# A change to a kernel

A Trainium2 kernel in raw Bass. Each change is traced through the code before it is run; then its result is given, and at the end why.

## The inputs

From the reference program:

~~~python
kernel_name = 'mk_decoder_postln_d1_seqx_r8_25d5a0'
~~~

The reference program's inputs, by name, type and shape:

~~~text
x: float32 [32, 128, 128]
ctx_1024: float32 [32, 128, 128]
L0_attn_Wq: float32 [128, 128]
L0_attn_bq: float32 [128]
L0_attn_Wk: float32 [128, 128]
L0_attn_bk: float32 [128]
L0_attn_Wv: float32 [128, 128]
L0_attn_bv: float32 [128]
L0_xattn_Wq: float32 [128, 128]
L0_xattn_Wk: float32 [128, 128]
L0_xattn_Wv: float32 [128, 128]
L0_xattn_Wo: float32 [128, 128]
L0_ffn_gate_w: float32 [8, 128]
L0_ffn_gate_b: float32 [8]
L0_ffn_w1: float32 [8, 128, 256]
L0_ffn_b1: float32 [8, 256]
L0_ffn_w2: float32 [8, 256, 128]
L0_ffn_b2: float32 [8, 128]
~~~

## The kernel

This version passes the check below. Parts that the changes do not touch are left out, as marked.

~~~python
import concourse.bass as bass
from concourse import mybir
from contextlib import ExitStack
F32 = mybir.dt.float32
BF16 = mybir.dt.bfloat16
F32R = mybir.dt.float32r
ALU = mybir.AluOpType
ACT = mybir.ActivationFunctionType
AX = mybir.AxisListType.X
P = 128
EPS = 1e-5
MASKED = -1e30
LOWEST = -3e38
def decoder_layer(nc, x, x_t, ctx_t, w_qkv, b_qkv, xwq_t, xwk_t, xwv_t, xwo_t, gate_t, gate_b, w1, b1, w2, b2, out):
    NB, S, D = x.shape
    E, _, HID = w1.shape
    GB = 2
    T = GB * S
    NG = NB // GB
    NH, DH = 16, 8
    NJ = NH // 2
    QUADS = NH // 4
    UNITS = GB * QUADS
    LAG = 2
    SCALE = float(DH) ** -0.5
    NHB = HID // P
    K_OUT = 32
    Q_PART = [0, 0, 0, 1, 1, 2]
    K_PART = [0, 1, 2, 0, 1, 0]
    TERMS = len(Q_PART)
    PAIR = 2 * DH
    M_ROW = TERMS * PAIR
    NMR = NJ * GB
    N_FILLS = 9
    assert D == P and S == P and NHB == 2 and M_ROW + 6 <= P
    with ExitStack() as ctx:
        def sb(name, shape, dt=F32):
            return ctx.enter_context(nc.sbuf_tensor(name, shape, dt))
        def sem(name):
            return ctx.enter_context(nc.semaphore(name))
# ... lines 41 to 98 left out
        r2 = sb("r2", [P, GB, D])
        x2 = sb("x2", [P, GB, D])
        x2T = sb("x2T", [P, T])
        x2_hi = sb("x2_hi", [P, T], F32R)
# ... lines 103 to 107 left out
        chosen = sb("chosen", [P, GB, E])
        lsh = sb("lsh", [P, GB, E])
        eg = sb("eg", [P, GB, E])
        gsum = sb("gsum", [P, GB])
        grec = sb("grec", [P, GB])
        gmul = sb("gmul", [P, GB, E])
        gates = sb("gates", [P, GB, P])
        gT = sb("gT", [P, GB, S])
        hs = sb("hs", [P, 2, NHB, T])
        acc = sb("acc", [P, 2, GB, D])
        o_s = sb("o_s", [P, GB, D])
        stats = [sb(f"stats{n}", [P, GB, 6]) for n in range(3)]
        mv = [sb(f"mv{n}", [P, GB, 2]) for n in range(3)]
        veps = [sb(f"veps{n}", [P, GB]) for n in range(3)]
        rstd = [sb(f"rstd{n}", [P, GB]) for n in range(3)]
        W = [ctx.enter_context(nc.psum_tensor(f"W{n}", [P, 512], F32)) for n in range(5)]
        HB = [ctx.enter_context(nc.psum_tensor(f"HB{n}", [P, 512], F32)) for n in range(2)]
        YB = ctx.enter_context(nc.psum_tensor("YB", [P, 512], F32))
        const_step, dve_set, consts_ready = sem("const_step"), sem("dve_set"), sem("consts_ready")
        bias_in, bias_step, bias_ready = sem("bias_in"), sem("bias_step"), sem("bias_ready")
        attn_w_in, xattn_w_in, expert_w_in = sem("attn_w_in"), sem("xattn_w_in"), sem("expert_w_in")
        w1_hi_done, w1_lo_done = sem("w1_hi_done"), sem("w1_lo_done")
        x_in, xT_in, cT_in, q_in, k_in, m_in = (sem(n) for n in ("x_in", "xT_in", "cT_in", "q_in", "k_in", "m_in"))
        gateb_in_stores = sem("gateb_in_stores")
        qkv_ps, mk_ps, eqT_ps, gh_ps, r_ps, attn_ps = (sem(n) for n in ("qkv_ps", "mk_ps", "eqT_ps", "gh_ps", "r_ps", "attn_ps"))
        x1T_ps, kq_ps, v_ps = (sem(n) for n in ("x1T_ps", "kq_ps", "v_ps"))
        s_ps, mT_ps, st_ps, av_ps, oo_ps, onT_ps, y_ps = (sem(n) for n in ("s_ps", "mT_ps", "st_ps", "av_ps", "oo_ps", "onT_ps", "y_ps"))
        x2T_ps, lg_ps, gT_ps, b2_ps, h_ps, ye_ps = (sem(n) for n in ("x2T_ps", "lg_ps", "gT_ps", "b2_ps", "h_ps", "ye_ps"))
        e_done, mk_done, eqT_done, r_done, x1T_done = (sem(n) for n in ("e_done", "mk_done", "eqT_done", "r_done", "x1T_done"))
        p1_done, p2_done, exp_done, oT_done, onT_done, mT_done = (sem(n) for n in ("p1_done", "p2_done", "exp_done", "oT_done", "onT_done", "mT_done"))
        x2T_done, x2_hi_done, eg_done, gT_done, h_done = (sem(n) for n in ("x2T_done", "x2_hi_done", "eg_done", "gT_done", "h_done"))
        nmax_done, rs1_done, kn_done, kv_done, gh_done, r1_done, x1_done = (
            sem(n) for n in ("nmax_done", "rs1_done", "kn_done", "kv_done", "gh_done", "r1_done", "x1_done"))
        vaug_done, rest_done, p3_done, q_zb_done, nm_done, nm_step = (
            sem(n) for n in ("vaug_done", "rest_done", "p3_done", "q_zb_done", "nm_done", "nm_step"))
        rden_done, on_done, r2_done, x2_done, x2_lo_done = (sem(n) for n in ("rden_done", "on_done", "r2_done", "x2_done", "x2_lo_done"))
        lg_done, top_step, sum_step, gates_done, acc0_done = (sem(n) for n in ("lg_done", "top_step", "sum_step", "gates_done", "acc0_done"))
        acc_done, o_done = sem("acc_done"), sem("o_done")
        stats_done = [sem(f"stats{n}_done") for n in range(3)]
        mv_done = [sem(f"mv{n}_done") for n in range(3)]
        sel_done = sem("sel_done")
        veps_done = [sem(f"veps{n}_done") for n in range(3)]
        rstd_done = [sem(f"rstd{n}_done") for n in range(3)]
        def wait(eng, s, value):
            if not (isinstance(value, int) and value <= 0):
                eng.wait_ge(s, value)
        def hold(eng, s, value):
            at_least = value if isinstance(value, int) else eng.snap(eng.to_reg(value))
            eng.wait_ge(consts_ready, 1)
            eng.wait_ge(s, at_least)
        def waits(eng, *pairs):
            known = [(s, v if isinstance(v, int) else eng.snap(eng.to_reg(v))) for s, v in pairs]
            for s, v in known:
                wait(eng, s, v)
        def turn(t, par, do):
            def run(step, back, *more):
                if not isinstance(t, int) or 0 <= t - back < NG:
                    do(step, t - back, (par + back) % 2, *more)
            run("project", 0)
            run("score_maxima", 1, 0)
            run("score_maxima", 1, 1)
            run("transpose_x2", 2)
            run("feature_maxima", 0)
            run("score_maxima", 1, 2)
            run("split_x2", 2)
            run("load_next", -1)
            run("score_maxima", 1, 3)
            run("gate_logits", 2)
            run("score_maxima", 1, 4)
            run("hidden", 2, 0)
            run("top_two", 2)
            run("score_maxima", 1, 5)
            run("hidden", 2, 1)
            run("normalise_k", 0)
            run("weigh", 2)
            run("keep_k", 0)
            run("score_maxima", 1, 6)
            run("gates", 2)
            run("expert_out", 2, 0)
            run("score_maxima", 1, 7)
            run("hidden", 2, 2)
            run("transpose_gates", 2)
            run("landmarks", 0)
            run("split_maxima", 1)
            run("send_maxima", 1)
            run("gate_bias", 2)
            run("gather", 2, 0)
            run("key_products", 0)
            run("project_k", 0)
            run("first_part", 0, 0)
            run("moments_out", 3)
            run("expert_out", 2, 1)
            run("gather", 2, 1)
            run("combine_products", 0)
            run("other_parts", 0, 0)
            run("norm_out", 3)
            run("hidden", 2, 3)
            run("self_output", 0)
            run("load_next_x", -1)
            run("attend", 1, 0)
            run("expert_out", 2, 2)
            run("attend", 1, 1)
            run("gather", 2, 2)
            run("norm_x1", 0)
            run("hidden", 2, 4)
            run("attend", 1, 2)
            run("expert_out", 2, 3)
            run("gather", 2, 3)
            run("attend", 1, 3)
            run("transpose_x1", 0)
            run("hidden", 2, 5)
            run("attend", 1, 4)
            run("project_q", 0)
            run("expert_out", 2, 4)
            run("first_part", 0, 1)
            run("gather", 2, 4)
            run("attend", 1, 5)
            run("collect", 1, 0)
            run("other_parts", 0, 1)
            run("hidden", 2, 6)
            run("attend", 1, 6)
            run("normalise", 1, 0)
            run("expert_out", 2, 5)
            run("gather", 2, 5)
            run("attend", 1, 7)
            run("transpose_on", 1, 0)
            run("attend", 1, 8)
            run("project_v", 0)
            run("cross_output", 1, 0)
            run("attend", 1, 9)
            run("collect", 1, 1)
            run("spread_q", 0, 0)
            run("hidden", 2, 7)
            run("normalise", 1, 1)
            run("keep_v", 0)
            run("expert_out", 2, 6)
            run("gather", 2, 6)
            run("transpose_on", 1, 1)
            run("spread_q", 0, 1)
            run("expert_out", 2, 7)
            run("cross_output", 1, 1)
            run("moments_x2", 1)
            run("gather", 2, 7)
            run("norm_x2", 1)
        LOOP = (3, NG - 1)
        def pipeline(eng, do):
            for t in range(LOOP[0]):
                turn(t, t % 2, do)
            with eng.Fori(LOOP[0], LOOP[1] - 1, 2) as t:
                turn(t, LOOP[0] % 2, do)
                turn(t + 1, (LOOP[0] + 1) % 2, do)
            for t in range(LOOP[1], NG + 3):
                turn(t, t % 2, do)
        assert (LOOP[1] - LOOP[0]) % 2 == 0
        block = ctx.enter_context(nc.Block())
        @block.sync
        def _(sp):
            def load_tokens_t(g):
                wait(sp, qkv_ps, g * GB)
                sp.dma_start(xT_s[:, :], x_t[:, bass.ds(g * T, T)]).then_inc(xT_in, 16)
            def load_tokens(g):
                wait(sp, r1_done, g * GB)
                sp.dma_start(x_s[:, :, :], x[bass.ds(g * GB, GB), :, :].rearrange("b s d -> s b d")).then_inc(x_in, 16)
            def load_context(g):
                waits(sp, (v_ps, g), (kq_ps, 2 * g))
                sp.dma_start(cT_s[:, :], ctx_t[:, bass.ds(g * T, T)]).then_inc(cT_in, 16)
            def do(step, g, par, *more):
                if step == "send_maxima":
                    sp.wait_ge(mT_done, g + 1)
                    for n in range(2):
                        sp.dma_start(q_zb[M_ROW + 3 * n:M_ROW + 3 * n + 3, n, :, :, :].rearrange("p j b s -> p (j b s)"),
                                     mT[3 * NMR * n:3 * NMR * (n + 1), :]).then_inc(m_in, 16)
                elif step == "load_next" and not (isinstance(g, int) and g == 0):
                    load_tokens_t(g)
                elif step == "load_next_x" and not (isinstance(g, int) and g == 0):
                    load_tokens(g)
                elif step == "first_part":
                    q = more[0]
                    if q:
                        waits(sp, (q_zb_done, 2 * g), (p1_done, 2 * g + 2))
                    else:
                        waits(sp, (st_ps, UNITS * (g - 1)), (p1_done, 2 * g + 1))
                    for part, done in ((0, None), (1, p2_done), (2, p3_done)):
                        if done:
                            sp.wait_ge(done, 2 * g + 1 + q)
                        for n in range(TERMS):
                            rows = slice(PAIR * n, PAIR * n + PAIR)
                            if (Q_PART if q else K_PART)[n] == part:
                                dst = q_dn[rows, :, :, :] if q else k_dn[rows, par, :, :, :]
                                sp.dma_start(dst.rearrange("d j b s -> d j (b s)"), parts[:, q, part, :]).then_inc(q_in if q else k_in, 16)
                elif step == "project_v" and not (isinstance(g, int) and g == NG - 1):
                    load_context(g + 1)
# ... lines 300 to 316 left out
        def _(pool):
# ... lines 318 to 323 left out
            for m in (ident, ident_b):
                pool.affine_select(out=m[:, :], in_=m[:, :], compare_op=ALU.not_equal, fill=1.0, base=0,
                                   pattern=[[-1, P]], channel_multiplier=1).then_inc(const_step, 1)
            pv = pairs[:, :].rearrange("p (j w) -> p j w", w=2)
            pool.affine_select(out=pv, in_=pv, compare_op=ALU.is_ge, fill=0.0, base=0,
                               pattern=[[-2, P // 2], [0, 2]], channel_multiplier=1).then_inc(const_step, 1)
            pool.affine_select(out=mask4[:, :, :], in_=mask4[:, :, :], compare_op=ALU.is_ge, fill=MASKED, base=0,
                               pattern=[[0, 4], [-1, S]], channel_multiplier=1).then_inc(const_step, 1)
            pool.affine_select(out=m_tmp[:, :], in_=m_tmp[:, :], compare_op=ALU.is_ge, fill=0.0,
                               base=-M_ROW, pattern=[[0, 1]], channel_multiplier=1).then_inc(const_step, 1)
            pool.affine_select(out=par_tmp[:, :], in_=par_tmp[:, :], compare_op=ALU.is_ge, fill=0.0,
                               base=0, pattern=[[-PAIR, P // PAIR]], channel_multiplier=1).then_inc(const_step, 1)
            pool.wait_ge(const_step, 14)
            pool.affine_select(out=pv, in_=pv, compare_op=ALU.is_ge, fill=0.0, base=1,
                               pattern=[[2, P // 2], [0, 2]], channel_multiplier=-1).then_inc(const_step, 1)
            pool.affine_select(out=m_tmp[:, :], in_=m_tmp[:, :], compare_op=ALU.is_ge, fill=0.0,
                               base=M_ROW + 5, pattern=[[0, 1]], channel_multiplier=-1).then_inc(const_step, 1)
            pool.affine_select(out=par_tmp[:, :], in_=par_tmp[:, :], compare_op=ALU.is_ge, fill=0.0,
                               base=DH - 1, pattern=[[PAIR, P // PAIR]], channel_multiplier=-1).then_inc(const_step, 1)
            def inverse_deviation(g, n):
                pool.wait_ge(mv_done[n], g + 1)
                pool.tensor_tensor(veps[n][:, :], mv[n][:, :, 1], eps_s[:, :], ALU.add).then_inc(veps_done[n], 1)
                pool.wait_ge(veps_done[n], g + 1)
                pool.tensor_tensor(rstd[n][:, :], veps[n][:, :], mhalf[:, :], ALU.pow).then_inc(rstd_done[n], 1)
            def do(step, g, par, *more):
                if step == "self_output":
                    inverse_deviation(g, 0)
                elif step == "attend":
                    for u in [more[0] - 1] if 1 <= more[0] <= UNITS else []:
                        hold(pool, exp_done, UNITS * g + u + 1)
                        pool.affine_select(out=at[:, u % 3, :, :], in_=at[:, u % 3, :, :], compare_op=ALU.is_ge, fill=0.0,
                                           base=0, pattern=[[0, 4], [1, S]], channel_multiplier=-1).then_inc(sel_done, 1)
                elif step == "moments_x2":
                    inverse_deviation(g, 1)
                elif step == "moments_out":
                    inverse_deviation(g, 2)
                elif step == "norm_out":
                    hold(pool, o_done, GB * (g + 1))
                    pool.dma_start(out[bass.ds(g * GB, GB), :, :].rearrange("b s d -> s b d"), o_s[:, :, :]).then_inc(gateb_in_stores, 16)
            pipeline(pool, do)
            pool.wait_ge(gateb_in_stores, 16 * (NG + 1))
        @block.scalar
        def _(act):
            def do(step, g, par, *more):
                if step == "hidden":
                    e = more[0]
                    act.wait_ge(h_ps, E * g + e + 1)
                    for n in range(NHB):
                        act.activation(hs[:, e % 2, n, :], HB[e % 2][:, n * T:n * T + T], ACT.Relu, bias=b1_s[:, e, n:n + 1]).then_inc(h_done, 1)
                elif step == "feature_maxima":
                    for b in range(GB):
                        act.wait_ge(nmax_done, GB * g + b + 1)
                        if b == 0:
                            wait(act, eqT_ps, g)
                            wait(act, kv_done, GB * g)
                            wait(act, x1_done, GB * g)
                        for n in range(2):
                            act.activation(eqk[:, b, n, :], W[4 - b][:, n * D:n * D + D], ACT.Exp, bias=nmax1[:, b, n:n + 1],
                                           accum_out=sum1[:, b, n:n + 1]).then_inc(e_done, 1)
                elif step == "transpose_gates":
                    act.wait_ge(gT_ps, g + 1)
                    act.activation(gT[:, :, :], W[2][:, 0:T].rearrange("p (b s) -> p b s", b=GB), ACT.Copy).then_inc(gT_done, 1)
                elif step == "weigh":
                    act.wait_ge(top_step, 7 * g + 6)
                    act.activation(eg[:, :, :], lsh[:, :, :], ACT.Exp).then_inc(eg_done, 1)
                elif step == "keep_k":
                    for b in range(GB):
                        act.wait_ge(rs1_done, GB * g + b + 1)
                        act.activation(kn[:, b, :], eqk[:, b, 1, :], ACT.Copy, scale=rs1[:, b, 1:2]).then_inc(kn_done, 1)
                elif step == "landmarks":
                    act.wait_ge(eqT_ps, g + 1)
                    act.activation(eqT[:, :], W[0][:, 0:T], ACT.Copy).then_inc(eqT_done, 1)
                    act.wait_ge(mk_ps, g + 1)
                    act.activation(mkkv[:, :, 0, :], W[1][:, 0:T].rearrange("p (b d) -> p b d", b=GB), ACT.Copy).then_inc(mk_done, 1)
                elif step == "send_maxima":
                    act.wait_ge(mT_ps, g + 1)
                    act.activation(mT[:, :], W[3][0:2 * 3 * NMR, 0:S // 2].bitcast(BF16), ACT.Copy).then_inc(mT_done, 1)
                elif step == "key_products":
                    act.wait_ge(gh_ps, g + 1)
# ... lines 403 to 406 left out
                elif step == "transpose_x1":
                    act.wait_ge(x1T_ps, g + 1)
                    act.activation(x1T[:, :], W[4][:, 0:T], ACT.Copy).then_inc(x1T_done, 1)
                elif step == "first_part":
                    q = more[0]
                    act.wait_ge(kq_ps, 2 * g + 1 + q)
                    wait(act, q_in if q else k_in, 16 * TERMS * g)
                    act.activation(parts[:, q, 0, :], W[4][:, T * q:T * q + T], ACT.Copy).then_inc(p1_done, 1)
                elif step == "other_parts":
# ... lines 416 to 418 left out
                elif step == "attend":
                    for u in more if more[0] < UNITS else []:
                        act.wait_ge(st_ps, UNITS * g + u + 1)
                        wait(act, av_ps, UNITS * g + u - 2)
                        act.activation(at[:, u % 3, :, :], W[u % 2][:, :].rearrange("p (h s) -> p h s", h=4),
                                       ACT.Exp, scale=SCALE).then_inc(exp_done, 1)
# ... lines 425 to 432 left out
                elif step == "keep_v":
                    wait(act, av_ps, UNITS * g)
                    act.wait_ge(v_ps, g + 1)
                    act.activation(vaug[:, :, :, 0:DH], W[0][:, 0:T].rearrange("p (b h d) -> p b h d", b=GB, h=NH), ACT.Copy).then_inc(vaug_done, 1)
# ... lines 437 to 445 left out
        def _(pe):
            mm = nc.tensor.matmul
            def do(step, g, par, *more):
                first = isinstance(g, int) and g == 0
                if step == "gate_logits":
                    pe.wait_ge(x2T_done, g + 1)
                    wait(pe, acc_done, GB * E * g)
                    for b in range(GB):
                        last = mm(YB[:, b * P:b * P + P], x2T[:, b * S:b * S + S], gate_s[:, :], start=True, stop=True)
                    last.then_inc(lg_ps, 1)
                elif step == "hidden":
# ... lines 457 to 466 left out
                    last.then_inc(h_ps, 1)
                elif step == "expert_out":
                    e = more[0]
                    pe.wait_ge(h_done, NHB * (E * g + e + 1))
                    if e == 0:
                        pe.wait_ge(lg_done, g + 1)
                    else:
                        pe.wait_ge(acc_done, GB * (E * g + e))
                    for b in range(GB):
                        for n in range(NHB):
                            last = mm(YB[:, b * D:b * D + D], hs[:, e % 2, n, b * S:b * S + S], w2_s[:, e, n, :],
                                      start=(n == 0), stop=(n == NHB - 1))
                    last.then_inc(ye_ps, 1)
                elif step == "project":
                    pe.wait_ge(xT_in, 16 * (g + 1))
                    if first:
                        pe.wait_ge(attn_w_in, 16)
                        pe.wait_ge(bias_ready, 1)
                        pe.wait_ge(consts_ready, 1)
                    wait(pe, rest_done, 2 * g)
                    for b in range(GB):
                        if b == 1:
                            wait(pe, r2_done, GB * (g - 1))
                        mm(W[4 - b][:, 0:3 * D], xT_s[:, b * S:b * S + S], wqkv_s[:, :], start=True, stop=False)
                        mm(W[4 - b][:, 0:3 * D], ones_b[:, :], bias_m[:, :], start=False, stop=True).then_inc(qkv_ps, 1)
                elif step == "score_maxima":
                    if more[0] == 0:
                        pe.wait_ge(k_in, 16 * TERMS * (g + 1))
                        pe.wait_ge(q_zb_done, 2 * (g + 1))
                        pe.wait_ge(vaug_done, g + 1)
                        wait(pe, exp_done, UNITS * g)
                    for u in more:
                        b, quad = u // QUADS, u % QUADS
# ... lines 500 to 502 left out
                        for c in range(4):
                            h = 4 * quad + c
                            last = mm(W[u % 2][:, c * S:c * S + S], q_zb[:, h % 2, h // 2, b, :], k_dn[:, par, h // 2, b, :],
                                      start=False, stop=(c == 3), skip_group_check=True)
                        last.then_inc(s_ps, 1)
                elif step == "transpose_gates":
                    pe.wait_ge(gates_done, g + 1)
                    for b in range(GB):
                        last = nc.tensor.transpose(W[2][:, b * S:b * S + S], gates[:, b, :], ident[:, :])
                    last.then_inc(gT_ps, 1)
                elif step == "gate_bias":
                    pe.wait_ge(gT_done, g + 1)
                    for b in range(GB):
                        last = mm(W[2][:, T + b * D:T + b * D + D], gT[:, b, :], b2_s[:, :], start=True, stop=True)
                    last.then_inc(b2_ps, 1)
                elif step == "landmarks":
                    pe.wait_ge(e_done, 2 * GB * (g + 1))
                    wait(pe, nm_done, UNITS * g)
                    for b in range(GB):
                        last = nc.tensor.transpose(W[0][:, b * S:b * S + S], eqk[:, b, 0, :], ident[:, :])
                    last.then_inc(eqT_ps, 1)
                    pe.wait_ge(kn_done, GB * (g + 1))
                    mm(W[1][:, 0:T], pairs[:, :], kn[:, :, :], start=True, stop=True).then_inc(mk_ps, 1)
                elif step == "send_maxima":
                    pe.wait_ge(nm_step, 4 * (g + 1))
                    if isinstance(g, int) and g + 1 >= NG:
                        pe.wait_ge(r2_done, GB * g)
                    else:
                        pe.wait_ge(kv_done, GB * (g + 2))
                    nc.tensor.transpose(W[3][0:2 * 3 * NMR, 0:S // 2].bitcast(BF16), nm_p[:, :, :, :].rearrange("p n k r -> p (n k r)"),
                                        ident_b[:, :]).then_inc(mT_ps, 1)
                elif step == "key_products":
                    pe.wait_ge(mk_done, g + 1)
                    pe.wait_ge(eqT_done, g + 1)
                    pe.wait_ge(kv_done, GB * (g + 1))
                    for b in range(GB):
                        last = mm(W[0][:, b * 2 * D:(b + 1) * 2 * D], kn[:, b, :], mkkv[:, b, :, :], start=True, stop=True)
                    last.then_inc(gh_ps, 1)
                elif step == "combine_products":
                    pe.wait_ge(gh_done, g + 1)
                    for b in range(GB):
                        last = mm(W[1][:, b * D:b * D + D], gh[:, b, 0, :], gh[:, b, 1, :], start=True, stop=True)
                    last.then_inc(r_ps, 1)
                elif step == "self_output":
                    pe.wait_ge(r_done, g + 1)
                    wait(pe, mT_done, g)
                    for b in range(GB):
                        last = mm(W[2][:, b * D:b * D + D], eqT[:, b * S:b * S + S], r_s[:, b, :], start=True, stop=True)
                    last.then_inc(attn_ps, 1)
                elif step == "project_k":
                    pe.wait_ge(cT_in, 16 * (g + 1))
                    pe.wait_ge(kv_done, GB * (g + 1))
                    if first:
                        pe.wait_ge(xattn_w_in, 64)
                    mm(W[4][:, 0:T], xwk_s[:, :], cT_s[:, :], start=True, stop=True).then_inc(kq_ps, 1)
                elif step == "transpose_x1":
                    pe.wait_ge(rest_done, 2 * g + 1)
                    pe.wait_ge(x1_done, GB * (g + 1))
                    for b in range(GB):
                        last = nc.tensor.transpose(W[4][:, b * S:b * S + S], x1[:, par, b, :], ident[:, :])
                    last.then_inc(x1T_ps, 1)
                elif step == "project_q":
                    pe.wait_ge(x1T_done, g + 1)
                    mm(W[4][:, T:2 * T], xwq_s[:, :], x1T[:, :], start=True, stop=True).then_inc(kq_ps, 1)
                elif step == "attend":
                    if more[0] == 0:
                        pe.wait_ge(m_in, 16 * 2 * (g + 1))
                        if not (isinstance(g, int) and g + 1 >= NG):
                            pe.wait_ge(gh_done, g + 2)
                            pe.wait_ge(r_done, g + 2)
                    if more[0] == LAG and not (isinstance(g, int) and g + 1 >= NG):
                        pe.wait_ge(r1_done, GB * (g + 2))
                    for u in more:
                        if u < UNITS:
                            b, quad = u // QUADS, u % QUADS
                            if u >= 2:
                                pe.wait_ge(exp_done, UNITS * g + u - 1)
                            for j in range(2):
                                pair = 2 * quad + j
                                last = mm(W[u % 2][:, j * 2 * S:(j + 1) * 2 * S], k_dn[:, par, pair, b, :], q_zb[:, :, pair, b, :],
                                          start=True, stop=True)
                            last.then_inc(st_ps, 1)
                        if u >= LAG:
                            v = u - LAG
                            b, quad = v // QUADS, v % QUADS
                            pe.wait_ge(sel_done, UNITS * g + v + 1)
                            for c in range(4):
                                last = mm(W[2 + b][K_OUT * c:K_OUT * c + K_OUT, quad * S:quad * S + S],
                                          vaug[:, b, 4 * quad + c, :], at[:, v % 3, c, :], start=True, stop=True,
                                          tile_position=(0, K_OUT * c))
                            last.then_inc(av_ps, 1)
                elif step == "project_v":
                    wait(pe, exp_done, UNITS * g)
                    for b in range(GB):
                        last = mm(W[0][:, b * D:b * D + D], cT_s[:, b * S:b * S + S], xwv_s[:, :], start=True, stop=True)
                    last.then_inc(v_ps, 1)
                elif step == "normalise":
                    for b in more:
                        pe.wait_ge(oT_done, GB * g + b + 1)
                        for c in range(QUADS):
                            last = nc.tensor.transpose(W[2 + b][:, c * P:c * P + P], oT[:, b, c, :], ident[:, :])
                        last.then_inc(oo_ps, 1)
                elif step == "transpose_on":
                    for b in more:
                        pe.wait_ge(on_done, GB * g + b + 1)
                        nc.tensor.transpose(W[2 + b][:, 0:S], on[:, b, :], ident[:, :]).then_inc(onT_ps, 1)
                elif step == "cross_output":
                    for b in more:
                        pe.wait_ge(onT_done, GB * g + b + 1)
                        mm(W[2 + b][:, D:2 * D], onT[:, b, :], xwo_s[:, :], start=True, stop=True).then_inc(y_ps, 1)
                elif step == "transpose_x2":
# ... lines 614 to 617 left out
                    for b in range(GB):
                        last = nc.tensor.transpose(W[2][:, b * S:b * S + S], x2[:, b, :], ident[:, :])
                    last.then_inc(x2T_ps, 1)
            pipeline(pe, do)
        @block.vector
        def _(dve):
            fills = [(ones_b, 1.0), (gate_s, 0.0), (b2_s, 0.0), (q_dn, 0.0), (vaug, 0.0), (gates, 0.0),
                     (two, LOWEST), (lg, LOWEST), (nm_p, 0.0)]
            for tile, value in fills:
# ... lines 627 to 632 left out
            dve.wait_ge(dve_set, N_FILLS + 3)
            dve.tensor_scalar(parity[:, 1:2], parity[:, 0:1], -1.0, 1.0, ALU.mult, ALU.add).then_inc(consts_ready, 1)
            dve.wait_ge(bias_in, 16)
            dve.tensor_copy(bias_p[:, 0, :], bias_bc[:, :]).then_inc(bias_step, 1)
# ... lines 637 to 643 left out
            dve.wait_ge(bias_step, 5)
            dve.scalar_tensor_tensor(bias_t[:, 1, :], bias_p[:, 1, :], ident[:, 1:2], bias_t[:, 0, :], ALU.mult, ALU.add).then_inc(bias_step, 1)
            dve.wait_ge(bias_step, 6)
            dve.scalar_tensor_tensor(bias_m[:, :], bias_p[:, 2, :], ident[:, 2:3], bias_t[:, 1, :], ALU.mult, ALU.add).then_inc(bias_ready, 1)
            def moments(g, n, src):
                for b in range(GB):
                    last = dve.bn_stats(stats[n][:, b, :], src[:, b, :])
                last.then_inc(stats_done[n], 1)
                hold(dve, stats_done[n], g + 1)
                for b in range(GB):
                    last = dve.bn_aggr(mv[n][:, b, :], stats[n][:, b, :])
                last.then_inc(mv_done[n], 1)
            def norm(g, n, src, dst, done):
                dve.wait_ge(rstd_done[n], g + 1)
                for b in range(GB):
                    dve.tensor_scalar(dst[:, b, :], src[:, b, :], mv[n][:, b, 0:1], rstd[n][:, b:b + 1], ALU.subtract, ALU.mult).then_inc(done, 1)
            def do(step, g, par, *more):
                if step == "gate_logits":
                    dve.wait_ge(lg_ps, g + 1)
                    dve.tensor_tensor(lg[:, :, 0:E], YB[:, 0:T].rearrange("p (b e) -> p b e", b=GB)[:, :, 0:E],
                                      gateb_s[:, :].unsqueeze(1).broadcast_to([P, GB, E]), ALU.add).then_inc(lg_done, 1)
                    hold(dve, lg_done, g + 1)
                    for b in range(GB):
                        dve.max(top[:, b, :], lg[:, b, 0:E]).then_inc(top_step, 1)
                    dve.wait_ge(top_step, 7 * g + 2)
                    dve.tensor_copy(two[:, :, 0:2], top[:, :, 0:2]).then_inc(top_step, 1)
                    dve.tensor_tensor(lsh[:, :, :], lg[:, :, 0:E], top[:, :, 0:1].broadcast_to([P, GB, E]), ALU.subtract).then_inc(top_step, 1)
                elif step == "top_two":
                    hold(dve, top_step, 7 * g + 4)
                    for b in range(GB):
                        dve.match_replace(rep[:, b, :], two[:, b, :], lg[:, b, :], LOWEST).then_inc(top_step, 1)
                    dve.wait_ge(top_step, 7 * g + 6)
                    dve.tensor_tensor(chosen[:, :, :], lg[:, :, 0:E], rep[:, :, 0:E], ALU.not_equal).then_inc(top_step, 1)
                elif step == "weigh":
                    dve.wait_ge(eg_done, g + 1)
                    dve.reduce_sum(gsum[:, :], eg[:, :, :], AX).then_inc(sum_step, 1)
                    dve.wait_ge(sum_step, 3 * g + 1)
                    dve.reciprocal(grec[:, :], gsum[:, :]).then_inc(sum_step, 1)
                    dve.wait_ge(top_step, 7 * g + 7)
                    dve.tensor_tensor(gmul[:, :, :], eg[:, :, :], chosen[:, :, :], ALU.mult).then_inc(sum_step, 1)
                elif step == "gates":
                    dve.wait_ge(sum_step, 3 * g + 3)
                    dve.tensor_tensor(gates[:, :, 0:E], gmul[:, :, :], grec[:, :].unsqueeze(2).broadcast_to([P, GB, E]), ALU.mult).then_inc(gates_done, 1)
                elif step == "gate_bias":
                    dve.wait_ge(b2_ps, g + 1)
                    dve.tensor_tensor(acc[:, par, :, :], W[2][:, T:2 * T].rearrange("p (b d) -> p b d", b=GB), x2[:, :, :], ALU.add).then_inc(acc0_done, 1)
                elif step == "gather":
                    e = more[0]
                    dve.wait_ge(ye_ps, E * g + e + 1)
                    for b in range(GB):
                        if e:
                            dve.wait_ge(acc_done, GB * (E * g + e - 1) + b + 1)
                        else:
                            dve.wait_ge(acc0_done, g + 1)
                        dve.scalar_tensor_tensor(acc[:, par, b, :], YB[:, b * D:b * D + D], gates[:, b, e:e + 1], acc[:, par, b, :],
                                                 ALU.mult, ALU.add).then_inc(acc_done, 1)
                elif step == "norm_x1":
                    norm(g, 0, r1, x1[:, par, :, :], x1_done)
                elif step == "moments_x2":
                    dve.wait_ge(r2_done, GB * (g + 1))
                    moments(g, 1, r2)
                elif step == "norm_x2":
                    norm(g, 1, r2, x2, x2_done)
                    if isinstance(g, int) and g == 0:
                        dve.wait_ge(w1_hi_done, 1)
                        dve.tensor_tensor(w1_lo[:, :, :], w1_s[:, :, :], w1_hi[:, :, :].bitcast(F32), ALU.subtract).then_inc(w1_lo_done, 1)
                elif step == "moments_out":
                    dve.wait_ge(acc_done, GB * E * (g + 1))
                    moments(g, 2, acc[:, par, :, :])
                elif step == "norm_out":
                    dve.wait_ge(gateb_in_stores, 16 * (g + 1))
                    norm(g, 2, acc[:, par, :, :], o_s, o_done)
                elif step == "feature_maxima":
                    for b in range(GB):
                        dve.wait_ge(qkv_ps, GB * g + b + 1)
                        wait(dve, e_done, 2 * GB * g)
                        dve.tensor_reduce(nmax1[:, b, :], W[4 - b][:, 0:2 * D].rearrange("p (n d) -> p n d", n=2), AX, ALU.max,
                                          negate=True).then_inc(nmax_done, 1)
                elif step == "spread_q":
                    dve.wait_ge(q_in, 16 * TERMS * (g + 1))
                    wait(dve, st_ps, UNITS * g)
                    for n in more:
                        dve.tensor_scalar(q_zb[:, n, :, :, :], q_dn[:, :, :, :], parity[:, n:n + 1], None, ALU.mult).then_inc(q_zb_done, 1)
                elif step == "score_maxima":
                    for u in more:
                        b, quad = u // QUADS, u % QUADS
                        dve.wait_ge(s_ps, UNITS * g + u + 1)
                        dve.tensor_reduce(nm[:, :, 2 * quad:2 * quad + 2, b], W[u % 2][:, :].rearrange("p (j r s) -> p r j s", j=2, r=2), AX,
                                          ALU.max, negate=True).then_inc(nm_done, 1)
                elif step == "split_maxima":
                    dve.wait_ge(nm_done, UNITS * (g + 1))
                    wait(dve, mT_ps, g)
                    src = nm[:, :, :, :].rearrange("p n j b -> p n (j b)")
                    res = nm_r[:, :, :, :].rearrange("p n j b -> p n (j b)")
# ... lines 738 to 752 left out
                elif step == "self_output":
                    dve.wait_ge(x_in, 16 * (g + 1))
                    dve.wait_ge(attn_ps, g + 1)
                    for b in range(GB):
                        dve.scalar_tensor_tensor(r1[:, b, :], W[2][:, b * D:b * D + D], rs1[:, b, 0:1], x_s[:, b, :],
                                                 ALU.mult, ALU.add).then_inc(r1_done, 1)
                    dve.wait_ge(r1_done, GB * (g + 1))
                    moments(g, 0, r1)
                elif step == "first_part":
                    q = more[0]
                    dve.wait_ge(p1_done, 2 * g + 1 + q)
# ... lines 764 to 768 left out
                elif step == "normalise":
                    for b in more:
# ... lines 771 to 774 left out
                        dve.tensor_tensor(on[:, b, :].rearrange("p (h d) -> p h d", h=NH), heads[:, :, 0:DH],
                                          rden[:, b, :].unsqueeze(2).broadcast_to([P, NH, DH]), ALU.mult).then_inc(on_done, 1)
                elif step == "cross_output":
                    for b in more:
                        dve.wait_ge(y_ps, GB * g + b + 1)
                        dve.tensor_tensor(r2[:, b, :], W[2 + b][:, D:2 * D], x1[:, par, b, :], ALU.add).then_inc(r2_done, 1)
                elif step == "split_x2":
                    dve.wait_ge(x2T_done, g + 1)
# ... lines 783 to 786 left out
_ORDER = ["x", "x_t", "ctx_t", "w_qkv", "b_qkv", "xwq_t", "xwk_t", "xwv_t", "xwo_t", "gate_t", "gate_b", "w1", "b1", "w2", "b2"]
def kernel(**inputs):
# ... lines 789 to 795 left out
    def by_parity(w):
        return w.T.reshape(d, 8, 2, 8).transpose(0, 2, 3, 1).reshape(d, d)
# ... lines 798 to 816 left out
    for name in _ORDER:
        v = _np.ascontiguousarray(laid[name])
        arrays[f"in_{name}"] = v
        args.append(nc.dram_tensor(f"in_{name}", v.shape, _mybir.dt.from_np(v.dtype), kind="ExternalInput").ap())
    args.append(nc.dram_tensor("out_0", a["x"].shape, _mybir.dt.float32, kind="ExternalOutput").ap())
# ... lines 822 to 825 left out
~~~

## The check

Each version is built for the chip and then run in the instruction-level simulator with its race detector on. The run must end, and the outputs must be finite and agree with the reference within bounds. A version can fail by a data race, a semaphore race, a deadlock, NaN or inf, wrong values, a read of memory that it has not written, or a refusal by the build. The simulator fills memory that was never written with NaN and refuses most reads of bytes that still belong to an earlier tile. The race detector takes semaphore waits and drains, with what follows from them, as order. Queue order serves between TensorE's matmuls and transposes, except in the row-tile case below; on another engine it does not order a compute instruction's write after an earlier compute instruction's read, whatever the distance. It also counts as data races, when nothing orders them, two engines on one PSUM bank and 32-partition quadrant, reads included; two matmuls from different row tiles of one tiling mode into one bank and quadrant; and two Pool instructions in which different Q7 cores both read or both write the same 16 partitions, the cores being counted from each operand's start partition. A wait on an engine's compute instruction covers its earlier compute instructions. Most reads of SBUF or PSUM bytes last written under another tensor's name are refused, padding included.

## Change 1, to the kernel above

~~~diff
--- before.py
+++ after.py
@@ -141,7 +141,7 @@
         vaug_done, rest_done, p3_done, q_zb_done, nm_done, nm_step = (
             sem(n) for n in ("vaug_done", "rest_done", "p3_done", "q_zb_done", "nm_done", "nm_step"))
         rden_done, on_done, r2_done, x2_done, x2_lo_done = (sem(n) for n in ("rden_done", "on_done", "r2_done", "x2_done", "x2_lo_done"))
-        lg_done, top_step, sum_step, gates_done, acc0_done = (sem(n) for n in ("lg_done", "top_step", "sum_step", "gates_done", "acc0_done"))
+        lg_done, top_step, sum_step, gates_done, bias_done = (sem(n) for n in ("lg_done", "top_step", "sum_step", "gates_done", "bias_done"))
         acc_done, o_done = sem("acc_done"), sem("o_done")
         stats_done = [sem(f"stats{n}_done") for n in range(3)]
         mv_done = [sem(f"mv{n}_done") for n in range(3)]
@@ -184,20 +184,21 @@
             run("score_maxima", 1, 6)
             run("gates", 2)
             run("expert_out", 2, 0)
+            run("gather", 2, 0)
+            run("project_k", 0)
             run("score_maxima", 1, 7)
             run("hidden", 2, 2)
             run("transpose_gates", 2)
             run("landmarks", 0)
             run("split_maxima", 1)
+            run("expert_out", 2, 1)
+            run("first_part", 0, 0)
             run("send_maxima", 1)
             run("gate_bias", 2)
-            run("gather", 2, 0)
             run("key_products", 0)
-            run("project_k", 0)
-            run("first_part", 0, 0)
+            run("gather", 2, 1)
+            run("add_bias", 2)
             run("moments_out", 3)
-            run("expert_out", 2, 1)
-            run("gather", 2, 1)
             run("combine_products", 0)
             run("other_parts", 0, 0)
             run("norm_out", 3)
@@ -241,12 +242,13 @@
             run("normalise", 1, 1)
             run("keep_v", 0)
             run("expert_out", 2, 6)
+            run("store", 3)
             run("gather", 2, 6)
             run("transpose_on", 1, 1)
+            run("cross_output", 1, 1)
+            run("expert_out", 2, 7)
+            run("moments_x2", 1)
             run("spread_q", 0, 1)
-            run("expert_out", 2, 7)
-            run("cross_output", 1, 1)
-            run("moments_x2", 1)
             run("gather", 2, 7)
             run("norm_x2", 1)
         LOOP = (3, NG - 1)
@@ -357,7 +359,7 @@
                     inverse_deviation(g, 1)
                 elif step == "moments_out":
                     inverse_deviation(g, 2)
-                elif step == "norm_out":
+                elif step == "store":
                     hold(pool, o_done, GB * (g + 1))
                     pool.dma_start(out[bass.ds(g * GB, GB), :, :].rearrange("b s d -> s b d"), o_s[:, :, :]).then_inc(gateb_in_stores, 16)
             pipeline(pool, do)
@@ -545,7 +547,7 @@
                     last.then_inc(r_ps, 1)
                 elif step == "self_output":
                     pe.wait_ge(r_done, g + 1)
-                    wait(pe, mT_done, g)
+                    wait(pe, bias_done, g - 1)
                     for b in range(GB):
                         last = mm(W[2][:, b * D:b * D + D], eqT[:, b * S:b * S + S], r_s[:, b, :], start=True, stop=True)
                     last.then_inc(attn_ps, 1)
@@ -570,6 +572,8 @@
                         if not (isinstance(g, int) and g + 1 >= NG):
                             pe.wait_ge(gh_done, g + 2)
                             pe.wait_ge(r_done, g + 2)
+                    if more[0] == LAG:
+                        wait(pe, bias_done, g)
                     if more[0] == LAG and not (isinstance(g, int) and g + 1 >= NG):
                         pe.wait_ge(r1_done, GB * (g + 2))
                     for u in more:
@@ -684,18 +688,21 @@
                 elif step == "gates":
                     dve.wait_ge(sum_step, 3 * g + 3)
                     dve.tensor_tensor(gates[:, :, 0:E], gmul[:, :, :], grec[:, :].unsqueeze(2).broadcast_to([P, GB, E]), ALU.mult).then_inc(gates_done, 1)
-                elif step == "gate_bias":
+                elif step == "add_bias":
                     dve.wait_ge(b2_ps, g + 1)
-                    dve.tensor_tensor(acc[:, par, :, :], W[2][:, T:2 * T].rearrange("p (b d) -> p b d", b=GB), x2[:, :, :], ALU.add).then_inc(acc0_done, 1)
+                    dve.wait_ge(acc_done, GB * (E * g + 2))
+                    dve.tensor_tensor(acc[:, par, :, :], W[2][:, T:2 * T].rearrange("p (b d) -> p b d", b=GB), acc[:, par, :, :], ALU.add).then_inc(bias_done, 1)
                 elif step == "gather":
                     e = more[0]
                     dve.wait_ge(ye_ps, E * g + e + 1)
                     for b in range(GB):
-                        if e:
+                        if e == 0:
+                            dve.wait_ge(gates_done, g + 1)
+                        elif e == 2:
+                            dve.wait_ge(bias_done, g + 1)
+                        else:
                             dve.wait_ge(acc_done, GB * (E * g + e - 1) + b + 1)
-                        else:
-                            dve.wait_ge(acc0_done, g + 1)
-                        dve.scalar_tensor_tensor(acc[:, par, b, :], YB[:, b * D:b * D + D], gates[:, b, e:e + 1], acc[:, par, b, :],
+                        dve.scalar_tensor_tensor(acc[:, par, b, :], YB[:, b * D:b * D + D], gates[:, b, e:e + 1], (acc[:, par, b, :] if e else x2[:, b, :]),
                                                  ALU.mult, ALU.add).then_inc(acc_done, 1)
                 elif step == "norm_x1":
                     norm(g, 0, r1, x1[:, par, :, :], x1_done)
~~~

### Trace

1. The diff, in order.
 - Semaphore `acc0_done` is replaced by `bias_done`.
 - In `turn`, `gather 2,0` and `project_k` go up after `expert_out 2,0`. `expert_out 2,1` and `first_part 0,0` go up before `send_maxima`. `gather 2,1` and the new `add_bias` stand after `key_products`.
 - A `store` step is added late. `cross_output 1,1`, `expert_out 2,7` and `moments_x2` now precede `spread_q 0,1`.
 - The Pool store moves from `norm_out` to `store` (`o_s`, `gateb_in_stores`).
 - PE `self_output` waits `bias_done, g - 1` in place of `mT_done, g` (W[2]).
 - PE `attend` at LAG adds `bias_done, g`.
 - DVE adds the bias in place into `acc` after expert 1. `gather` e=0 seeds from `x2`; e=2 waits on `bias_done`.

2. Arithmetic of `acc`. Before: bias + x2, then experts 0 to 7. Now: e=0 writes y0·gate + x2, e=1 adds, `add_bias` adds W[2][:, T:2T], and e=2 onward adds. The terms are the same in another fp32 order. `add_bias` has one PSUM input and one SBUF input, and `gather` likewise, so the operands are legal for VectorE.

3. Ordering in `acc`, group 0, GB=2. Gather 0 makes `acc_done` 1, 2; gather 1 waits 1 and 2, and makes 3, 4. `add_bias` waits `GB * (E * g + 2)` = 4, then sets `bias_done` 1. Gather 2 waits `bias_done` 1. Gather 3 waits `GB*(0+2)+b+1` = 5, 6, which are gather 2's increments. For group g everything shifts by 2·E. `add_bias` does not touch `acc_done`, so `expert_out` and `moments_out` counts still hold. Closed.

4. Does gather 0 read `x2` and `gates` with order? `gates_done, g + 1` comes from the DVE write of `gates`, later on the DVE than last turn's `norm_x2`, so that wait covers both. WAR: `norm_x2` overwrites `x2` at the turn's end on the same engine, where queue order is not enough. Gather 1 waits on gather 0's `acc_done` in between, so the read is complete. Group g's first write to `acc[:, par]` happens in turn g+2; group g-2's `norm_out` read was in turn g+1, with DVE self-waits between. Closed.

5. YB. `expert_out` e=1 waits `acc_done >= GB*(E*g+1)`, both halves of gather 0, before writing YB. Does the PE stall forever there? DVE gather 0 needs `ye_ps` from `expert_out 2,0`, already queued ahead on the PE, and it precedes the DVE's `score_maxima 7`. No cycle.

6. W[2] after the dropped `mT_done` wait. Turn t: `gate_bias` (group t-2) writes columns 256..511; the DVE reads them in `add_bias`, giving `bias_done` = t-1. The next PE write is `self_output` with g=t, waiting g-1 = t-1. Exact. t=0 and t=1 give values no greater than 0, skipped; t=2 waits 1, group 0. At t=NG there is no `self_output`; `attend` LAG has g=NG-1 and waits `bias_done` NG-1, group NG-2's add. At t=NG+1 no later W[2] write follows. Closed in every trip.

7. What did `mT_done, g` guard? ACT reads W[3] into `mT`. The PE's next W[3] write is `attend` with b=1, after `m_in >= 32(g+1)`; SP starts those DMAs only after `sp.wait_ge(mT_done, g + 1)`. So W[3] stays ordered.

8. `project_k` on W[4] now precedes `landmarks`, which held the PE's `e_done` wait. Can it overwrite W[4] while ACT's Exp still reads it? It waits `kv_done, GB*(g+1)`. The body that increments `kv_done` lies in the left-out DVE lines 738 to 752. The passing check would flag a DVE read of W[4] against ACT's read of the same bank when nothing orders them, so a `kv` copy out of that bank likely comes after the Exps there. The wait then carries those reads. If `kv_done` belonged to a DVE step after `score_maxima 7`, the PE would hang; `normalise_k` stands earlier and is the natural place, but the lines are not printed. This remains the only open point. Earlier W[4] users are behind `rest_done, 2 * g` in `project`.

9. SP queue: `first_part 0,0` now precedes `send_maxima 1` and blocks on `p1_done`, `p2_done`, `p3_done` at 2g+1. Does producing them need `m_in`? `m_in` is waited on by PE `attend 1,0`, which follows `self_output`. `other_parts` on ACT and DVE precedes that step. Before it ACT needs `mT_ps`, `gh_ps` and the products; the DVE needs `ye_ps` and `b2_ps`. All are PE work ahead of `attend`. ACT `send_maxima` waits only on `mT_ps`. No ring. k_dn[par] of group t was last read by group t-2, and `st_ps, UNITS*(g-1)` covers it. ACT's `k_in` wait, 96·g, makes the earlier batch complete before `p1_done`.

10. ACT and DVE order for `first_part 0,0`: `kq_ps` 2g+1 is from `project_k`, earlier on the PE. The DVE waits `p1_done`, so the two engines' W[4] reads are separated. `transpose_x1` still waits `rest_done` 2g+1. hs[1] is rewritten by `hidden 2,3`, behind `expert_out 2,1` on the PE; PE writes land in order and `h_ps` carries that.

11. The store. Group g: `norm_out` waits `gateb_in_stores` 16(g+1), the gate-bias load plus stores 0..g-1; the Pool then waits `o_done` 2(g+1) and stores later in the same turn. The next `norm_out` waits 16(g+2), so `o_s` is not overwritten early, and only one DMA is in flight on that semaphore. Back 3 runs through t=NG+2, and the closing wait 16(NG+1) matches. Pool steps between do not depend on it.

12. Turn tail. PE: expert 6, transpose_on, cross_output, expert 7. DVE: gather 6, cross_output, moments_x2, spread_q 1, gather 7, norm_x2. `y_ps` needs `onT_done`, ACT's own work. Expert 7 needs gather 6, ahead. `spread_q` keeps its `q_in` and `st_ps` waits; `score_maxima` waits `q_zb_done` next turn. No cycle. `moments_x2` still waits for `r2_done`.

13. Weighing: each relocated access has its own wait. The riskiest is the PE's overwrite of W[2] after the later bias read, closed by `wait(pe, bias_done, g - 1)` and the LAG wait for the tail. The residue is the unseen `kv_done` site, where a hang would come first. The forecast is a pass.

Verdict before the run: it passes the check (chance of passing: 87 in 100).

### Result

The version passed the check.

## Why change 1 passed

A near version failed with a data race:

~~~text
PsumBankConflict: PSUM bank conflict (core 0): PE WRITE(W2) and the earlier DVE READ(W2) both use PSUM bank 2, partitions 0-31, and nothing orders them: the earlier instruction is DVE instruction #122 and engine PE is only synchronized with DVE instructions through #118.
Prior Instruction I-3511 : DVE TensorTensor wait:S[acc_done]>=4 out=[dt.float32@acc_set:[[512, 128], [1, 256]]] in=[dt.float32@W2_set+256:[[512, 128], [1, 256]], dt.float32@acc_set:[[512, 128], [1, 256]]] op=AluOpType.add  update:S[bias_done]++1
[cut]
~~~

From that version to this one:

~~~diff
--- before.py
+++ after.py
@@ -548,5 +548,5 @@
                 elif step == "self_output":
                     pe.wait_ge(r_done, g + 1)
-                    wait(pe, mT_done, g)
+                    wait(pe, bias_done, g - 1)
                     for b in range(GB):
                         last = mm(W[2][:, b * D:b * D + D], eqT[:, b * S:b * S + S], r_s[:, b, :], start=True, stop=True)
@@ -573,4 +573,6 @@
                             pe.wait_ge(gh_done, g + 2)
                             pe.wait_ge(r_done, g + 2)
+                    if more[0] == LAG:
+                        wait(pe, bias_done, g)
                     if more[0] == LAG and not (isinstance(g, int) and g + 1 >= NG):
                         pe.wait_ge(r1_done, GB * (g + 2))
~~~

The place most likely to break is the later bias read of PSUM W[2]. In the kernel before the change, the DVE add stood at `gate_bias`. PE `expert_out 2,1` came after it and before `self_output`, with `pe.wait_ge(acc_done, GB * (E * g + e))`. That waits on gather 0, which follows the add on the DVE, so it ordered the bank.

Now `expert_out 2,1` is issued earlier and `add_bias` comes after gather 1, so that wait no longer reaches the add. `wait(pe, bias_done, g - 1)` does: in turn 2, g=2, it waits for 1, group 0's add. The near version kept `wait(pe, mT_done, g)` there. Its message names the DVE add with `acc_done >= 4`, which is `GB * (E * 0 + 2)`, against a PE write of W2 synchronized only through DVE #118, not #122. The PE instruction is not printed; it is likely `self_output` in turn 2.

The second new wait, at LAG, names the add directly for g = NG-1, where no `self_output` runs and the `r1_done` wait is skipped. By the printed code the Pool also orders that case: its `moments_out` waits on `mv_done[2]`, which the DVE increments after the add, and it stands ahead of the select whose `sel_done` the PE awaits before it writes W[2]. That case alone is not run. The rule, from the check and the message, is that two engines on one bank and quadrant must be ordered. The PSUM page of the Trainium skill likewise reports `PSUM_COLLISION`.

On a chip. No chip run of this version is shown, and a pass in the simulator leaves that open.

The trace in hindsight. The forecast was right. Step 6 decided it: its turn-by-turn count of `bias_done` against `g - 1`, and the LAG wait at turn NG, recount correctly. It did not say which wait had protected the old position, namely `expert_out 2,1` waiting on gather 0. No step fails in substance, but the wording in step 3 that everything shifts by 2·E fits only `acc_done`, per group; `bias_done` shifts by 1 per group.

Step 8 rested on the left-out lines around `kv_done` and called its placement natural; the pass shows no hang or race in that run. Step 12 relied on the left-out producer of `onT_done`. The pass settles these only for the simulator.

To carry over. When a PSUM read moves later on one engine and another engine's step moves earlier, recheck which wait now covers the read before the next write of that bank, including the last group, where other waits are skipped.
